# A change to a kernel

A Trainium2 kernel in raw Bass. Each change is traced through the code before it is run; then its result is given, and at the end why.

## The inputs

From the reference program:

~~~python
kernel_name = 'mk_decoder_postln_d2_seqx_r8_3e023a'
~~~

The reference program's inputs, by name, type and shape:

~~~text
x: float32 [4, 512, 128]
ctx_1024: float32 [4, 77, 128]
L0_attn_ln_gamma: float32 [128]
L0_attn_ln_beta: float32 [128]
L0_attn_Wq: float32 [128, 1024]
L0_attn_Wk: float32 [128, 1024]
L0_attn_Wv: float32 [128, 1024]
L0_attn_Wo: float32 [1024, 128]
L0_xattn_Wq: float32 [128, 1024]
L0_xattn_bq: float32 [1024]
L0_xattn_Wk: float32 [128, 1024]
L0_xattn_bk: float32 [1024]
L0_xattn_Wv: float32 [128, 1024]
L0_xattn_bv: float32 [1024]
L0_xattn_Wo: float32 [1024, 128]
L0_xattn_bo: float32 [128]
L0_xattn_ln_gamma: float32 [128]
L0_xattn_ln_beta: float32 [128]
L0_ffn_router_w: float32 [8, 128]
L0_ffn_w1: float32 [8, 512, 128]
L0_ffn_b1: float32 [8, 512]
L0_ffn_w2: float32 [8, 128, 512]
L0_ffn_b2: float32 [8, 128]
L1_attn_Wq: float32 [128, 1024]
L1_attn_Wk: float32 [128, 1024]
L1_attn_Wv: float32 [128, 1024]
L1_attn_Wg: float32 [128, 1024]
L1_attn_Wa: float32 [128, 16]
L1_attn_ba: float32 [16]
L1_attn_Wo: float32 [1024, 128]
L1_attn_gn_w: float32 [1024]
L1_attn_gn_b: float32 [1024]
L1_xattn_Wq: float32 [128, 512]
L1_xattn_Wk: float32 [128, 512]
L1_xattn_Wv: float32 [128, 512]
L1_xattn_Wo: float32 [512, 128]
L1_xattn_bo: float32 [128]
L1_ffn_Wr: float32 [128, 8]
L1_ffn_br: float32 [8]
L1_ffn_W1: float32 [8, 128, 256]
L1_ffn_b1: float32 [8, 256]
L1_ffn_W2: float32 [8, 256, 128]
L1_ffn_b2: float32 [8, 128]
~~~

## The kernel

This version passes the check below. Parts that the changes do not touch are left out, as marked.

~~~python
from contextlib import ExitStack
import concourse.bass as bass
from concourse import mybir
P = 128
ALU = mybir.AluOpType
ACT = mybir.ActivationFunctionType
AX = mybir.AxisListType.X
F32 = mybir.dt.float32
BF16 = mybir.dt.bfloat16
U32 = mybir.dt.uint32
F32R = mybir.dt.float32r
NB = 4
S = 512
NT = S // P
D = 128
# ... lines 16 to 20 left out
E = 8
# ... lines 22 to 25 left out
PB, PC, PD, PE_, PF = 4, 8, 12, 16, 20
# ... lines 27 to 50 left out
def decoder(nc, T):
    with ExitStack() as ctx:
        def sb(name, shape, dt=F32):
            return ctx.enter_context(nc.sbuf_tensor(name, shape, dt))
        sems = {}
        def sem(name):
            if name not in sems:
                sems[name] = ctx.enter_context(nc.semaphore(name))
            return sems[name]
        bank = [ctx.enter_context(nc.psum_tensor(f"bank{i}", [P, S], F32)) for i in range(8)]
# ... lines 61 to 64 left out
        res = sb("res", [P, NT, D])
        OT = sb("OT", [P, NPAIR, S])
# ... lines 67 to 103 left out
        HALF = (slice(0, DH), slice(DH, P))
# ... lines 105 to 111 left out
        after = const("after")
        block = const("block")
        iota = const("iota")
        def carve(at, n, count=1):
            return [work[:, at + i * n:at + (i + 1) * n] for i in range(count)], at + n * count
# ... lines 117 to 163 left out
        gnD, a = carve(a, 16, 8)
        (gn6,), a = carve(a, 8)
        gateD, a = carve(a, 8, 2)
# ... lines 167 to 170 left out
        def v3(ap, n):
            return ap.rearrange("p (n k) -> p n k", n=n)
# ... lines 173 to 177 left out
        Q, K, V_, GATE = range(4)
# ... lines 179 to 182 left out
        def th_buf(g):
            if g < 12:
                return thD[g % 8]
            return (thE, thD[4:8], thD[0:4], thE, thD[4:8])[(g - 12) // 4][g % 4]
        ALPHA_AT = (4, 2, 2)
# ... lines 188 to 192 left out
        def o_slot(w, p):
            if w // NB == 3:
                s = (8 * (w % NB) + p) % 12
                return OT[:, s, :] if s < 8 else oxD[s - 8]
            return OT[:, p, :]
# ... lines 198 to 204 left out
        def spread_norm(w):
            return (w + 1) // NB == 0
        def cross_tail(tail, w0, u):
            for b in range(NB - 1):
                k = u - 4 * b - 6
                if 0 <= k < 5:
                    for s in range(2 * k, 2 * k + 2):
                        tail(w0 + b, s)
# ... lines 213 to 218 stand in the diff
            return w if w < PC else w - NB
        def out_pieces(w):
            return 4 if w < NB - 1 else 1
        y_ready, yT_ready, yt_ready = sem("y_ready"), sem("yT_ready"), sem("yt_ready")
        x_ready, xTp_ready, xT_ready = sem("x_ready"), sem("xTp_ready"), sem("xT_ready")
        dve_chain, act_chain, pool_chain = sem("dve_chain"), sem("act_chain"), sem("pool_chain")
        dma_in = {k: sem("dma_" + k) for k in ("x0", "x", "small", "late", "woA",
# ... lines 226 to 231 left out
        ENDS = {0: [("a_pv", 32), ("a_o", 32)],
                1: [("B_s", 16)],
                2: [(f"M_ys{i}", 16 * len(range(i, TILES0, NY))) for i in range(NY)],
                3: [("y_ready", 11), ("d_og", 32)],
# ... lines 236 to 245 left out
        def pair(m_, b, t, k):
            i = (b * NT + t) * m_["k"] + k
            return slice(i, i + 1)
# ... lines 249 to 260 left out
        def take(pe, i, reader, value):
# ... lines 262 to 265 left out
            return bank[i]
        turn = [0]
        def take_next(pe, key, reader, value):
            i = 6 + turn[0] % 2
            turn[0] += 1
            where[key] = bank[i]
# ... lines 272 to 274 left out
        def _(sp):
# ... lines 276 to 294 left out
            def moe_tiles(m_, ph):
                rows_of = T[f"xs{ph}"].rearrange("(n p) d -> p n d", p=P)
                at = {}
                def tile_w(j):
                    J = m_["j0"] + j
                    at[j] = sp.value_load(xr[0:1, j:j + 1], min_val=0, max_val=XS_ROWS // P - 1)
                    if J >= NX:
                        sp.wait_ge(sem("M_y"), J - NX + 1)
                    sp.dma_start(slot(m_, J), T[f"w{ph}"][:, bass.ds(at[j] // (CAP // P), 1), :])\
                        .then_inc(sem(f"M_x{J % NX}"), 16)
                def tile_x(j):
                    J = m_["j0"] + j
                    sp.dma_start(xgM[J % NX], rows_of[:, bass.ds(at[j], 1), :]).then_inc(sem(f"M_x{J % NX}"), 16)
# ... lines 308 to 317 left out
            def moe_back(m_):
# ... lines 319 to 322 left out
                for b in range(NB):
                    at = (b % (4 // k)) * NT * k * D
                    if b >= 4 // k:
                        sp.wait_ge(sem("M_cb"), m_["b0"] + b - 1)
                    for i in range(k):
                        sp.dma_start(gat[:, at:at + NT * k * D].rearrange("p (t k d) -> p t k d", t=NT, k=k)[:, :, i, :],
# ... lines 329 to 343 left out
            for b in range(NB):
                if b % 2:
                    sp.wait_ge(sem("F_x"), b // 2 + 1)
                else:
                    sp.wait_ge(x_ready, PF + b // 2 + 1)
# ... lines 349 to 352 left out
        def _(pe):
            mm = nc.tensor.matmul
            def tail(w, s, last=False):
                ph = w // NB
                at = tail_steps(w)
                k, pieces = s - at[0], out_pieces(w)
                if 0 <= k < pieces and ph in (0, 1, 3, 4):
                    n = 4 if ph == 4 else 8
                    if k == 0:
                        pe.wait_ge(sem({0: "a_o", 1: "B_o", 3: "d_og", 4: "E_o"}[ph]), n * (w % NB + 1))
                        take_next(pe, ("y", w), yT_ready, yn(w) + 1)
                    for p in range(k * n // pieces, (k + 1) * n // pieces):
                        m = mm(where["y", w][:, :], out_w(ph)[:, p * P:(p + 1) * P], o_slot(w, p),
                               start=(p == 0), stop=(p == n - 1))
                    if k == pieces - 1:
                        m.then_inc(y_ready, 1)
                if s == at[1]:
                    pe.wait_ge(yT_ready, yn(w) + 1)
                    out = take_next(pe, ("yt", w), sem("sum_done"), yn(w) + 1)
                    for t in range(NT):
                        m = nc.tensor.transpose(out[:, t * P:(t + 1) * P], yT[:, t * P:(t + 1) * P], ident)
                    m.then_inc(yt_ready, 1)
                if s == at[4]:
                    turn_x(w)
            def turn_x(w):
                pe.wait_ge(x_ready, w + 1)
# ... lines 379 to 395 left out
            def a_qk(g, w, ready, done):
                b, p = g // 8, g % 8
                pe.wait_ge(sem("a_xnT"), b + 1)
                out = take_next(pe, (ready, g), sem(done), g + 1)
# ... lines 400 to 583 left out
            def moe(ph):
                m_ = MOE[ph]
                moe_logits(m_, 2)
                tail(m_["w0"] - 1, 0)
                moe_prefix(m_, 2)
                for s in range(1, 5):
                    tail(m_["w0"] - 1, s)
# ... lines 591 to 604 left out
            def d_alpha(b):
                pe.wait_ge(xT_ready, PC + b + 1)
                out = take_next(pe, ("d_al", b), sem("d_z"), b + 1)
                for t in range(NT):
                    m = mm(out[:, t * H:(t + 1) * H], xT_all[:, b, t * P:(t + 1) * P], rw[:, 16:32], start=True, stop=True)
                m.then_inc(sem("d_al"), 1)
# ... lines 611 to 623 left out
            def d_v(b, hf, t):
# ... lines 625 to 627 left out
                r, at = slice(t * P, (t + 1) * P), V_ * 1024 + hf * S
                mm(out[:, :], xh_D[b % 2][:, r], wD_high[:, at:at + S], start=True, stop=False)
                mm(out[:, :], xl_D[b % 2][:, r], wD_high[:, at:at + S], start=False, stop=False)
                mm(out[:, :], xh_D[b % 2][:, r], W1_low[:, at:at + S], start=False, stop=True).then_inc(sem("d_vp"), 1)
# ... lines 632 to 646 left out
            def d_proj(g, i):
# ... lines 648 to 650 left out
                reader = (sem("d_silu"), 2 * g + i + 1) if i < 2 else (sem("d_th"), g + 1)
                out = take_next(pe, ("d_p", g, i), *reader)
                r = slice(which * 1024 + p * P, which * 1024 + (p + 1) * P)
# ... lines 654 to 657 left out
            def d_scores(g):
                pe.wait_ge(sem("d_silu"), 2 * g + 2)
                out = [take(pe, 2 + hh, sem("d_at"), 2 * g + hh + 1) for hh in range(2)]
                for c in range(NT):
                    r = slice(c * P, (c + 1) * P)
# ... lines 663 to 679 left out
            def d_out(g):
# ... lines 681 to 683 left out
                out = take(pe, 5, sem("d_o"), g + 1)
# ... lines 685 to 688 left out
                for c in range(NT):
                    for hh in range(2):
                        at = hh * S + c * P
                        m = mm(out[hh * DH:(hh + 1) * DH, c * P:(c + 1) * P],
                               v3(vD[p // 4], NT)[:, c, (p % 4) * P + hh * DH:(p % 4) * P + (hh + 1) * DH],
                               atD[g % 3][:, at:at + P], start=False, stop=True, skip_group_check=True)
                m.then_inc(sem("d_pv"), 1)
            def d_mean(k, i):
                pe.wait_ge(sem("d_gv" if i else "d_gs"), k + 1)
                out = take_next(pe, ("d_gn", 2 * k + i), sem("d_gr"), 2 * k + i + 1)
                src = gnD[2][:, 0:4] if i else v3(gnD[0], 8)[:, 4 * (k % 2):4 * (k % 2) + 4, 0]
                mm(out[:, 0:4], block, src, start=True, stop=True).then_inc(sem("d_gp"), 1)
            def phase_d():
                loaded(pe, "D", DMA_COUNT["D"])
                turn_x(PC)
                d_alpha(0)
                for t in (0, 1):
                    d_v(0, 0, t)
                d_sums(0)
                for t in (2, 3):
                    d_v(0, 0, t)
                d_proj(0, 0)
                d_proj(0, 1)
# ... lines 712 to 718 stand in the diff
                    if g + 1 < 32:
                        d_proj(g + 1, 0)
                        d_proj(g + 1, 1)
                        d_decays(g + 1)
# ... lines 723 to 728 stand in the diff
                        d_proj(g - 1, 2)
                    if g < 32:
                        d_kturn(g)
                    if 2 <= g < 34:
                        d_out(g - 2)
                    if s in (2, 6) and g >= 6:
# ... lines 735 to 737 left out
                    if g >= 16:
                        tail(PD + b - 2, s + 8)
                    if g in TURN_AT:
                        turn_x(PC + TURN_AT[g])
                    if g < 32:
                        if b:
                            tail(PD + b - 1, s)
                        if s in (2, 3):
# ... lines 746 to 753 stand in the diff
                                d_v(b + 1, 0, 2 * s - 12)
                                d_v(b + 1, 0, 2 * s - 11)
            cross(1)
            moe(2)
            phase_d()
            cross(4)
            moe(5)
        @block_ctx.scalar
        def _(act):
            A = nc.scalar.activation
            chain = [0]
            def link(ins):
                chain[0] += 1
                ins.then_inc(act_chain, 1)
                act.wait_ge(act_chain, chain[0])
            def tail(w, s):
                ph, b = w // NB, w % NB
                at = tail_steps(w)
                if s == at[0] + out_pieces(w) - 1:
                    act.wait_ge(y_ready, yn(w) + 1)
                    if w:
                        act.wait_ge(yt_ready, yn(w))
                    src = where["y", w]
                    if ph in (1, 4):
                        A(yT[:, :], src[:, :], ACT.Identity, bias=col("bo0" if ph == 1 else "bo1")).then_inc(yT_ready, 1)
                    else:
                        A(yT[:, :], src[:, :], ACT.Copy).then_inc(yT_ready, 1)
                if s == at[4]:
                    keep_xT(w)
# ... lines 783 to 798 left out
            def a_evac(g, proj, dst, done, scale):
# ... lines 800 to 802 left out
                A(dst[g % 2], where[proj, g][:, :], ACT.Copy, scale=scale).then_inc(sem(done), 1)
# ... lines 804 to 807 left out
            def a_exp(u):
# ... lines 809 to 811 left out
                A(pA[u % 5], bank[u % 3][:, :], ACT.Exp, bias=nmax[:, u % 8:u % 8 + 1],
                  accum_out=rsum[0][:, u % 8:u % 8 + 1]).then_inc(sem("a_e"), 1)
            def a_pt(u):
# ... lines 815 to 818 left out
                A(v3(ptA[h % 4], NT)[:, :, t * P:(t + 1) * P], v3(bank[3 + u % 2][:, :], NT), ACT.Copy)\
                    .then_inc(sem("a_pt"), 1)
            def a_o(g):
# ... lines 822 to 824 left out
                A(OT[:, g % 8, :], bank[5][:, :], ACT.Copy).then_inc(sem("a_o"), 1)
# ... lines 826 to 837 left out
            for u in range(NU + 4):
                b, s, g, j = u // UNITS, u % UNITS, u // 8, u % 8
                if u < NU:
                    if b:
                        tail(b - 1, s)
# ... lines 843 to 888 left out
            def cross_o(c, b):
                n, np_ = c["n"], c["np"]
                act.wait_ge(y_ready, yn(c["w0"]) + b)
# ... lines 892 to 900 left out
            def cross_pt(c, b, t):
# ... lines 902 to 906 left out
                for q in range(nq):
                    k = nq * u + q
                    act.wait_ge(sem(n + "_t"), k + 1)
                    A(v3(ptB, H)[:, 4 * q:4 * q + 4, t * P:(t + 1) * P], v3(bank[3 + k % 2][:, :], NT), ACT.Copy)\
                        .then_inc(sem(n + "_pt"), 1)
            def cross(ph):
# ... lines 913 to 920 left out
                for u in range(NB * NT + 3):
# ... lines 922 to 924 left out
                    if u < NT:
                        for s in range(3 * u, 3 * u + 3):
                            tail(w0 - 1, s)
                    cross_tail(tail, w0, u)
# ... lines 929 to 943 left out
            def moe(ph):
# ... lines 945 to 947 left out
                for s in range(5):
                    tail(m_["w0"] - 1, s)
                moe_exp(m_, 3)
                enter(act, ph)
                for j in range(m_["tiles"]):
# ... lines 953 to 956 left out
                    for f in range(ft):
                        at = ft * P + f
                        i = A(hTM[J % 3][:, f * P:(f + 1) * P], bank[J % 3][:, f * P:(f + 1) * P], m_["func"],
                              bias=slot(m_, J)[:, at:at + 1])
# ... lines 961 to 969 left out
            def d_softplus(b):
                act.wait_ge(sem("d_az"), b + 1)
                link(A(spD[2], spD[1], ACT.Exp, scale=-1.0))
                A(spD[2], spD[2], ACT.Ln, bias=1.0).then_inc(sem("d_ln"), 1)
# ... lines 974 to 984 left out
            def d_decays(g):
# ... lines 986 to 990 left out
                A(elD[g % 3], bank[0][:, :], ACT.Exp, scale=-1.0).then_inc(sem("d_el"), 1)
# ... lines 992 to 995 left out
                for hh in range(2):
                    act.wait_ge(sem("d_la"), 2 * g + hh + 1)
                    for c in range(NT):
                        k = c * H + 2 * p + hh
                        i = A(dmD[g % 2][:, (NT * hh + c) * P:(NT * hh + c + 1) * P], bank[1 - hh][:, c * P:(c + 1) * P],
                              ACT.Exp, scale=-1.0, bias=lcD[b % 2][:, k:k + 1])
                    i.then_inc(sem("d_dm"), 1)
            def d_tanh(g, i):
# ... lines 1004 to 1009 left out
                else:
                    act.wait_ge(sem("d_gp_"), g + 1)
                    if 8 <= g < 12:
                        act.wait_ge(sem("d_og"), g - 7)
                    elif g >= 16:
                        act.wait_ge(sem("d_og"), g - 11)
                    elif g == 12:
                        act.wait_ge(sem("M_cb"), NB)
                    A(th_buf(g), src, ACT.Tanh, scale=0.5).then_inc(sem("d_th"), 1)
            def d_o(g):
                act.wait_ge(sem("d_pv"), g + 1)
                act.wait_ge(sem("d_bs"), g + 1)
                if g >= 12:
                    act.wait_ge(y_ready, yn(PD) + (g - 12) // 8 + 1)
                elif g == 0:
                    act.wait_ge(y_ready, PB + 4)
                A(o_slot(PD + g // 8, g % 8), bank[5][:, :], ACT.Copy).then_inc(sem("d_o"), 1)
# ... lines 1027 to 1033 left out
            def d_affine(k, pairs):
                act.wait_ge(sem("d_AB"), k + 1)
                act.wait_ge(sem("d_o"), 4 * k + 4)
                b, p0 = k // 2, 4 * (k % 2)
                for i in pairs:
                    o = o_slot(PD + b, p0 + i)
                    A(o, o, ACT.Identity, scale=gateD[k % 2][:, i:i + 1], bias=gateD[k % 2][:, 4 + i:5 + i])\
                        .then_inc(sem("d_on"), 1)
            def phase_d():
                enter(act, 3)
                keep_xT(PC)
                d_softplus(0)
                for t in range(NT):
                    d_v(0, 0, t)
                d_kdec(0)
# ... lines 1049 to 1055 stand in the diff
                        d_tanh(g + 1, 1)
# ... lines 1057 to 1068 stand in the diff
                        keep_xT(PC + TURN_AT[g])
                    if g < 32:
                        if b:
                            tail(PD + b - 1, s)
                        if s in (2, 3):
# ... lines 1074 to 1081 stand in the diff
                            if s in (6, 7):
                                d_v(b + 1, 0, 2 * s - 12)
                                d_v(b + 1, 0, 2 * s - 11)
                d_affine(7, (0, 1, 2, 3))
            cross(1)
            moe(2)
            phase_d()
# ... lines 1089 to 1091 left out
        def _(dve):
            V = nc.vector
            chain = [0]
            def link(ins):
                chain[0] += 1
                ins.then_inc(dve_chain, 1)
                dve.wait_ge(dve_chain, chain[0])
            def ln_stats(src):
                for t in range(NT):
                    i = V.bn_stats(bn[:, t, :], src[:, t, :])
                link(i)
                for t in range(NT):
                    i = V.bn_aggr(mv[:, t, :], bn[:, t, :])
                link(i)
                link(V.tensor_scalar(lnv[:, 0, :], mv[:, :, 1], EPS, None, ALU.add))
            def rsqrt(var, tmp, y):
                link(V.tensor_scalar(y.bitcast(U32), var.bitcast(U32), -0.5, 1597463007.0, ALU.mult, ALU.add))
                for _ in range(3):
                    link(V.tensor_tensor(tmp, y, y, ALU.mult))
                    link(V.scalar_tensor_tensor(out=tmp, in0=tmp, scalar=-0.5, in1=var, op0=ALU.mult, op1=ALU.mult))
                    link(V.scalar_tensor_tensor(out=y, in0=tmp, scalar=1.5, in1=y, op0=ALU.add, op1=ALU.mult))
            def ln_rstd():
                rsqrt(lnv[:, 0, :], lnv[:, 2, :], lnv[:, 1, :])
            def ln_apply(src, dst, rstd=True):
                if rstd:
                    ln_rstd()
                for t in range(NT):
                    i = V.tensor_scalar(dst[:, t, :], src[:, t, :], mv[:, t, 0:1], lnv[:, 1, t:t + 1],
                                        ALU.subtract, ALU.mult)
                return i
            def tail(w, s):
                ph, b = w // NB, w % NB
                at = tail_steps(w)
                x = x_all[:, 4 * b:4 * b + 4, :]
# ... lines 1126 to 1135 stand in the diff
                    if s == at[1] + 2:
                        ln_rstd()
                    if s == at[2]:
                        ln_apply(res, x, rstd=False).then_inc(x_ready, 1)
                elif ph == 1:
                    if s == at[2]:
                        ln_rstd()
                        gain = rows[:, ROWS["xg"][0]:ROWS["xg"][1]]
                        for t in range(NT):
                            i = V.scalar_tensor_tensor(out=res[:, t, :], in0=res[:, t, :], scalar=mv[:, t, 0:1], in1=gain,
                                                       op0=ALU.subtract, op1=ALU.mult)
                        link(i)
                        dve.wait_ge(sem("B_xb"), b + 1)
                        for t in range(NT):
                            i = V.scalar_tensor_tensor(out=res[:, t, :], in0=res[:, t, :], scalar=lnv[:, 1, t:t + 1],
                                                       in1=xb[:, t * D:(t + 1) * D], op0=ALU.mult, op1=ALU.add)
                        i.then_inc(sem("B_sum2"), 1)
                    if s == at[3]:
                        dve.wait_ge(sem("B_sum2"), b + 1)
                        ln_stats(res)
                        ln_apply(res, x).then_inc(x_ready, 1)
                elif s == at[2]:
                    ln_apply(res, x).then_inc(x_ready, 1)
            def split_rows(src, n, dst, read):
                link(V.tensor_copy(dst[0:n, :], src))
                V.tensor_tensor(spl_r[0:n, :], src, dst[0:n, :], ALU.subtract).then_inc(sem(read[0]), 1)
# ... lines 1162 to 1164 left out
                return V.tensor_tensor(dst[64:64 + n, :], spl_r[0:n, :], spl_m[0:n, :], ALU.subtract)
            def a_max(u):
# ... lines 1167 to 1169 left out
                V.tensor_reduce(nmax[:, u % 8:u % 8 + 1], bank[u % 3][:, :], AX, ALU.max, negate=True)\
                    .then_inc(sem("a_mx"), 1)
            def a_norm(u):
                r = slice(u % 8, u % 8 + 1)
# ... lines 1174 to 1178 left out
            ln_stats(x_all[:, 0:4, :])
            ln_apply(x_all[:, 0:4, :], v3(xn, NT)).then_inc(sem("a_xn"), 1)
# ... lines 1181 to 1188 left out
            for u in range(NU + 1):
# ... lines 1190 to 1194 left out
                if u < NU:
                    if b:
                        tail(b - 1, s)
                    if u == 22:
                        loaded(dve, "x", DMA_COUNT["x"])
                    if b + 1 < NB and s == 23:
                        ln_stats(x_all[:, 4 * b + 4:4 * b + 8, :])
                    if b + 1 < NB and s == 24:
                        ln_rstd()
                    if b + 1 < NB and s == 25:
                        dve.wait_ge(sem("a_xnp"), b + 1)
                        ln_apply(x_all[:, 4 * b + 4:4 * b + 8, :], v3(xn, NT), rstd=False).then_inc(sem("a_xn"), 1)
            def cross_k(c):
# ... lines 1208 to 1210 left out
                for p in range(c["np"]):
                    dve.wait_ge(sem(n + "_kp"), p + 1)
                    src = where[n + "k", p]
                    for hh in range(2):
                        r = slice(hh * DH, (hh + 1) * DH)
                        s_ = src[r, 0:NB * C].rearrange("p (b c) -> p b c", b=NB)
                        if c["bias"]:
                            i = V.tensor_scalar(kd[r, p, :, hh, :], s_, col("bk", p)[r, :], None, ALU.add)
# ... lines 1219 to 1221 left out
            def cross_sub(c, b, t):
# ... lines 1223 to 1227 left out
                for q, k in parts:
                    i = V.tensor_reduce(m[:, 6 * q:6 * q + 2 * k], v3(bank[q][:, 0:2 * k * C], 2 * k), AX, ALU.max)
# ... lines 1230 to 1232 left out
                for q, k in parts:
                    i = V.tensor_tensor(v3(pB[u % 3][:, 0:H * C], H)[:, 6 * q:6 * q + 2 * k, :], v3(bank[q][:, 0:2 * k * C], 2 * k),
                                        m[:, 6 * q:6 * q + 2 * k].unsqueeze(2).to_broadcast([P, 2 * k, C]), ALU.subtract)
                i.then_inc(sem(n + "_sub"), 1)
            def cross_norm(c, b, t):
# ... lines 1238 to 1243 left out
                link(V.tensor_reduce(statB[2][:, 0:hs], p, AX, ALU.add))
                V.reciprocal(statB[3 + u % 3][:, 0:hs], statB[2][:, 0:hs]).then_inc(sem(n + "_r"), 1)
            def cross(ph):
# ... lines 1247 to 1252 left out
                for u in range(NB * NT + 3):
# ... lines 1254 to 1258 left out
                    if u < NT:
                        for s in range(3 * u, 3 * u + 3):
                            tail(w0 - 1, s)
                    cross_tail(tail, w0, u)
# ... lines 1263 to 1270 left out
            def split_to(high, low, src):
                link(V.tensor_copy(high, src))
                return V.tensor_tensor(low, src, high.bitcast(F32), ALU.subtract)
            def moe_route1(m_, b):
# ... lines 1275 to 1278 left out
                if n == "C":
# ... lines 1280 to 1284 left out
                    V.tensor_tensor(lnv[:, 3, :], rt[:, 1, :, 1], rt[:, 1, :, 0], ALU.subtract).then_inc(sem("M_d"), 1)
# ... lines 1286 to 1289 left out
                else:
                    br = rows[:, ROWS["br"][0]:ROWS["br"][1]].unsqueeze(1).to_broadcast([P, 4, 8])
                    V.tensor_tensor(lg, src, br, ALU.add).then_inc(sem("M_lg"), 1)
                    dve.wait_ge(sem("M_lg"), m_["b0"] + b + 1)
                    link(V.tensor_reduce(rt[:, 3, :, 0], lg, AX, ALU.max))
                    V.tensor_tensor(rt[:, 1, :, :], lg, bc(rt[:, 3, :, 0:1]), ALU.subtract).then_inc(sem("M_d"), 1)
# ... lines 1296 to 1327 left out
            def moe_rank(m_, b):
# ... lines 1329 to 1333 left out
                for t in range(NT):
                    at = (NT * b + t) * E
                    link(V.tensor_tensor(run[:, at + E:at + 2 * E], run[:, at:at + E], src[:, n + t * E:n + (t + 1) * E], ALU.add))
                V.tensor_tensor(am[:, :], src[:, 0:n], run[:, b * n:(b + 1) * n], ALU.add).then_inc(sem("M_prer"), 1)
# ... lines 1338 to 1344 left out
                V.tensor_scalar(per_pair(s1, m_, b), to, -1.0, None, ALU.add).then_inc(sem("M_idx"), 1)
            def moe_map(m_):
# ... lines 1347 to 1364 left out
                V.tensor_tensor(xr[:, 0:n], row[:, 0:n], const("tile")[:, 0:n], ALU.add).then_inc(sem("M_xi"), 1)
            def moe(ph):
# ... lines 1367 to 1379 left out
                for j in range(n + 3):
# ... lines 1381 to 1386 left out
                    if j >= 3:
# ... lines 1388 to 1392 left out
                        V.scalar_tensor_tensor(out=idM[i % NY], in0=x[:, D:D + 1], scalar=ej[:, j - 3:j - 2], in1=x[:, D + 1:D + 2],
                                               op0=ALU.not_equal, op1=ALU.add)
                        V.tensor_tensor(yM[i % NY], bank[3 + i % 2][:, 0:D], slot(m_, i)[:, ft * P + ft:ft * P + ft + D], ALU.add)\
# ... lines 1396 to 1401 left out
            def close_two(m_, b):
                x = x_all[:, 4 * b:4 * b + 8, :]
                dve.wait_ge(x_ready, m_["w0"])
                for i in range(2):
                    dve.wait_ge(sem(f"M_g{b + i}"), 48)
                    for t in range(NT):
                        at = (b + i) * NT + t
                        j = V.scalar_tensor_tensor(out=x[:, NT * i + t, :], in0=gathered(m_, b + i, t, 0), scalar=wk[:, at:at + 1],
                                                   in1=x[:, NT * i + t, :], op0=ALU.mult, op1=ALU.add)
                link(j)
                for t in range(2 * NT):
                    j = V.bn_stats(bn2[:, t, :], x[:, t, :])
                link(j)
                for t in range(2 * NT):
                    j = V.bn_aggr(mv2[:, t, :], bn2[:, t, :])
                link(j)
                va, y, tmp, nb = (ln2[:, b // 2, i, :] for i in range(4))
                link(V.tensor_scalar(va, mv2[:, :, 1], EPS, None, ALU.add))
                rsqrt(va, tmp, y)
# ... lines 1421 to 1423 left out
                for t in range(NT):
                    j = V.tensor_scalar(x[:, t, :], x[:, t, :], y[:, t:t + 1], nb[:, t:t + 1], ALU.mult, ALU.add)
                j.then_inc(x_ready, 1)
            def close_x(m_, b):
                close_sum(m_, b)
                ln_stats(res)
                ln_apply(res, x_all[:, 4 * b:4 * b + 4, :]).then_inc(x_ready, 1)
            def close_step(m_, b, part):
                if part == 0:
                    close_sum(m_, b)
                elif part == 1:
                    ln_stats(res)
                    ln_rstd()
                elif part == 2:
                    ln_apply(res, x_all[:, 4 * b:4 * b + 4, :], rstd=False).then_inc(x_ready, 1)
            def close_sum(m_, b):
                x = x_all[:, 4 * b:4 * b + 4, :]
                w = per_pair(wk, m_, b)
                dve.wait_ge(x_ready, m_["w0"] + b)
                dve.wait_ge(sem(f"M_g{b}"), 32 + 16 * (m_["b0"] // NB))
                for k in range(m_["k"]):
                    for t in range(NT):
                        i = V.scalar_tensor_tensor(out=res[:, t, :], in0=gathered(m_, b, t, k), scalar=w[:, t, k:k + 1],
                                                   in1=(res if k else x)[:, t, :], op0=ALU.mult, op1=ALU.add)
# ... lines 1448 to 1457 left out
            def d_split_w(i):
                which, half = D_SPLITS[i]
                r = slice(which * 1024 + half * S, which * 1024 + (half + 1) * S)
                split_to(wD_high[:, r], W1_low[:, r], W1[:, r]).then_inc(sem("d_ws"), 1)
            def d_z(b):
                dve.wait_ge(sem("d_al"), b + 1)
                ba = rows[:, ROWS["ba"][0]:ROWS["ba"][1]].unsqueeze(1).to_broadcast([P, NT, H])
                V.tensor_tensor(v3(spD[0], NT), v3(where["d_al", b][:, 0:64], NT), ba, ALU.add).then_inc(sem("d_z"), 1)
                dve.wait_ge(sem("d_z"), b + 1)
                link(V.tensor_scalar(spD[1], spD[0], -1.0, None, ALU.mult))
                V.tensor_tensor(spD[1], spD[1], spD[0], ALU.max).then_inc(sem("d_az"), 1)
            def d_sp(b):
                dve.wait_ge(sem("d_ln"), b + 1)
                V.scalar_tensor_tensor(out=spD[3], in0=spD[0], scalar=0.0, in1=spD[2], op0=ALU.max, op1=ALU.add)\
# ... lines 1472 to 1477 left out
            def d_silu(g, i):
# ... lines 1479 to 1487 left out
                V.scalar_tensor_tensor(out=out, in0=th, scalar=1.0, in1=where["d_p", g, i][:, :],
                                       op0=ALU.add, op1=ALU.mult).then_inc(sem("d_silu"), 1)
            def d_kd(g):
# ... lines 1491 to 1496 left out
                V.tensor_tensor(kdD[g % 2].rearrange("p (c h d) -> p c h d", c=NT, h=2),
                                bank[4][:, :].rearrange("p (c h d) -> p c h d", c=NT, h=2), kdec, ALU.mult)\
                    .then_inc(sem("d_kd"), 1)
            def d_at(g):
# ... lines 1501 to 1503 left out
                for hh in range(2):
                    dve.wait_ge(sem("d_dm"), 2 * g + hh + 1)
                    r = slice(hh * S, (hh + 1) * S)
                    V.scalar_tensor_tensor(out=atD[g % 3][:, r], in0=bank[2 + hh][:, :], scalar=0.25, in1=dmD[g % 2][:, r],
                                           op0=ALU.mult, op1=ALU.mult).then_inc(sem("d_at"), 1)
            def d_st(g):
# ... lines 1510 to 1515 left out
                link(V.scalar_tensor_tensor(out=st, in0=v3(bank[4][:, 0:3 * P], NT - 1), scalar=0.25 * DH, in1=own,
                                            op0=ALU.mult, op1=ALU.mult))
                for c in (1, 2):
                    i = V.scalar_tensor_tensor(out=st[:, c, :], in0=st[:, c - 1, :], scalar=el[:, c * P + P - 1:c * P + P],
                                               in1=st[:, c, :], op0=ALU.mult, op1=ALU.add)
                    if c == 1:
                        link(i)
# ... lines 1523 to 1531 stand in the diff
                dve.wait_ge(sem("d_gp"), 2 * k + 1)
                if k >= 2:
                    dve.wait_ge(sem("d_AB"), k - 1)
                r = slice(4 * (k % 2), 4 * (k % 2) + 4)
                V.tensor_copy(gnD[7][:, r], where["d_gn", 2 * k][:, 0:4]).then_inc(sem("d_gr"), 1)
            def d_var(k):
                dve.wait_ge(sem("d_gp"), 2 * k + 2)
                r = slice(4 * (k % 2), 4 * (k % 2) + 4)
                va = gnD[3][:, r]
# ... lines 1541 to 1546 stand in the diff
                    dve.wait_ge(sem("d_on"), 4 * k + i + 1)
                    o = o_slot(PD + b, p0 + i)
                    V.scalar_tensor_tensor(out=o, in0=th_buf(4 * k + i), scalar=1.0, in1=o, op0=ALU.add, op1=ALU.mult)\
                        .then_inc(sem("d_og"), 1)
            def phase_d():
                enter(dve, 3)
                dve.wait_ge(sem("d_zero"), 1)
                loaded(dve, "D", DMA_COUNT["D"])
                d_split_x(0)
                d_split_w(0)
                d_z(0)
                d_split_w(1)
                d_sp(0)
                d_split_w(2)
# ... lines 1561 to 1567 stand in the diff
                    if g + 1 < 32:
                        d_silu(g + 1, 0)
# ... lines 1570 to 1598 stand in the diff
            phase_d()
            cross(4)
            moe(5)
        @block_ctx.gpsimd
        def _(pool):
            G = nc.gpsimd
            chain = [0]
            def link(ins):
                chain[0] += 1
                ins.then_inc(pool_chain, 1)
                pool.wait_ge(pool_chain, chain[0])
            link(G.memset(gat[:, :], 0.0))
            loaded(pool, "small", DMA_COUNT["small"])
            def blank(i):
                G.tensor_scalar(v3(gat[:, 0:16 * XW], 16)[:, :, D + 1], const("slot")[:, 0:16],
                                float(2 * NB * S + 2048 * i), None, ALU.add).then_inc(sem("zeroed"), 1)
            blank(0)
            G.memset(run[:, 0:E], 0.0).then_inc(sem("zeroed"), 1)
            for u in range(NB * UNITS):
# ... lines 1618 to 1621 left out
                G.tensor_tensor(pA[u % 5], pA[u % 5], rsum[1][:, u % 8:u % 8 + 1].to_broadcast([P, S]), ALU.mult)\
                    .then_inc(sem("a_n"), 1)
            def tail(w, s):
                b = w % NB
                if w // NB == 1 and s == tail_steps(w)[0]:
                    pool.wait_ge(x_ready, b + 1)
                    loaded(pool, "zero", DMA_COUNT["zero"])
                    if b:
                        pool.wait_ge(sem("B_sum2"), b)
                    shift = rows[:, ROWS["xb"][0]:ROWS["xb"][1]].unsqueeze(1).to_broadcast([P, NT, D])
                    G.tensor_tensor(v3(xb, NT), x_all[:, 4 * b:4 * b + 4, :], shift, ALU.add).then_inc(sem("B_xb"), 1)
            def cross(ph):
# ... lines 1634 to 1641 left out
                link(G.memset(kd[0:DH, 0:c["np"], :, 1, :], 0.0))
                G.memset(kd[DH:P, 0:c["np"], :, 0, :], 0.0).then_inc(sem(n + "_zero"), 1)
                if ph == 1:
                    enter(pool, ph)
                G.memset(vcB[DH:P, :], 0.0).then_inc(sem(n + "_zero"), 1)
                pool.wait_ge(sem(n + "_zero"), 2)
                for i in range(3):
                    z = G.memset(pB[i][:, 2 * c["np"] * C:2 * c["np"] * C + P - C], 0.0)
                z.then_inc(sem(n + "_zero"), 1)
                hs = 2 * c["np"]
                for u in range(NB * NT + 3):
                    if 1 <= u < NB * NT + 1:
# ... lines 1654 to 1656 left out
                        G.tensor_tensor(p, p, statB[3 + i][:, 0:hs].unsqueeze(2).to_broadcast([P, hs, C]), ALU.mult)\
                            .then_inc(sem(n + "_n"), 1)
                    cross_tail(tail, c["w0"], u)
                    if u == 15:
                        moe_scatter(MOE[ph + 1], 0)
            def moe_scatter(m_, b):
# ... lines 1663 to 1665 left out
                for t in range(NT):
                    for k in range(m_["k"]):
                        G.indirect_dma_start(T["xs2" if m_["n"] == "C" else "xs5"],
                                             bass.IndirectOffsetOnAxis(s1[:, pair(m_, b, t, k)], 0),
                                             x_ext[:, 4 * b + t, :], None).then_inc(sem("M_sc"), 16)
            def moe(ph):
                m_ = MOE[ph]
                tail(m_["w0"] - 1, 0)
# ... lines 1674 to 1677 left out
                for j in range(m_["tiles"]):
                    J = m_["j0"] + j
                    pool.wait_ge(sem("M_y"), J + 1)
                    G.indirect_dma_start(T["yt"], bass.IndirectOffsetOnAxis(idM[J % NY], 0), yM[J % NY], None)\
                        .then_inc(sem(f"M_ys{J % NY}"), 16)
            def phase_d():
                enter(pool, 3)
                G.memset(lselD, 0.0).then_inc(sem("d_zero"), 1)
# ... lines 1686 to 1692 stand in the diff
                    link(G.tensor_tensor(spl_r[0:H, :], spl_r[0:H, :], dst[0:H, :], ALU.subtract))
                    link(G.tensor_copy(spl_m[0:H, :], spl_r[0:H, :]))
                    link(G.tensor_copy(dst[32:32 + H, :], spl_m[0:H, :]))
                    G.tensor_tensor(dst[64:64 + H, :], spl_r[0:H, :], spl_m[0:H, :], ALU.subtract).then_inc(sem("d_lsel"), 1)
                    pool.wait_ge(sem("d_lsel"), b + 1)
                def deviation(k):
                    pool.wait_ge(sem("d_gr"), 2 * k + 1)
                    r = slice(4 * (k % 2), 4 * (k % 2) + 4)
                    own, v = v3(gnD[0], 8)[:, r, 0], gnD[2][:, 0:4]
                    link(G.tensor_tensor(v, own, gnD[7][:, r], ALU.subtract))
                    link(G.tensor_tensor(v, v, v, ALU.mult))
                    G.tensor_tensor(v, v, v3(gnD[0], 8)[:, r, 1], ALU.add).then_inc(sem("d_gv"), 1)
                def gate(k):
                    pool.wait_ge(sem("d_gr"), 2 * k + 2)
                    r = slice(4 * (k % 2), 4 * (k % 2) + 4)
                    va, y, t = gnD[3][:, r], gnD[6][:, r], gnD[4][:, 0:4]
                    for _ in range(3):
                        link(G.tensor_tensor(t, y, y, ALU.mult))
                        link(G.tensor_tensor(t, t, va, ALU.mult))
                        link(G.tensor_scalar(t, t, -0.5, 1.5, ALU.mult, ALU.add))
                        link(G.tensor_tensor(y, y, t, ALU.mult))
                    A_, B_ = gateD[k % 2][:, 0:4], gateD[k % 2][:, 4:8]
# ... lines 1715 to 1733 stand in the diff
                        pool.wait_ge(sem("d_el"), g + 1)
# ... lines 1735 to 1752 stand in the diff
            cross(4)
            moe(5)
def kernel(**inputs):
    import numpy as np
    import concourse.bacc as bacc
    from concourse.bass_utils import run_bass_kernel_spmd
    I = {k: np.asarray(v) for k, v in inputs.items()}
# ... lines 1760 to 1801 left out
    for ph in (2, 5):
# ... lines 1803 to 1808 left out
~~~

## The check

Each version is built for the chip and then run in the instruction-level simulator with its race detector on. The run must end, and the outputs must be finite and agree with the reference within bounds. A version can fail by a data race, a semaphore race, a deadlock, NaN or inf, wrong values, a read of memory that it has not written, or a refusal by the build. The simulator fills memory that was never written with NaN and refuses most reads of bytes that still belong to an earlier tile. The race detector takes semaphore waits and drains, with what follows from them, as order. Queue order serves between TensorE's matmuls and transposes, except in the row-tile case below; on another engine it does not order a compute instruction's write after an earlier compute instruction's read, whatever the distance. It also counts as data races, when nothing orders them, two engines on one PSUM bank and 32-partition quadrant, reads included; two matmuls from different row tiles of one tiling mode into one bank and quadrant; and two Pool instructions in which different Q7 cores both read or both write the same 16 partitions, the cores being counted from each operand's start partition. A wait on an engine's compute instruction covers its earlier compute instructions. Most reads of SBUF or PSUM bytes last written under another tensor's name are refused, padding included.

## Change 1, to the kernel above

~~~diff
--- before.py
+++ after.py
@@ -213,6 +213,8 @@
         def tail_steps(w):
             if w // NB in (1, 4) and w % NB < NB - 1:
                 return (0, 2, 4, 6, 8)
+            if w // NB == 3 and w % NB < NB - 1:
+                return (6, 7, 12, 12, 12)
             return TAIL[(w + 1) // NB]
         V_STEPS = ((49, 51, 57, 59), (17, 19, 25, 27))
         def yn(w):
@@ -712,7 +714,7 @@
                 d_decays(0)
                 d_decay_to(0, 0)
                 d_decay_to(0, 1)
-                for g in range(32 + 4):
+                for g in range(32 + 5):
                     b, s = g // 8, g % 8
                     if 1 <= g <= 32:
                         d_state(g - 1)
@@ -723,6 +725,8 @@
                         d_decay_to(g + 1, 0)
                     if g < 32:
                         d_scores(g)
+                    if g < 32 and b + 1 < NB and s == ALPHA_AT[b]:
+                        d_alpha(b + 1)
                     if g + 1 < 32:
                         d_decay_to(g + 1, 1)
                     if 1 <= g <= 32:
@@ -746,8 +750,6 @@
                             d_v(b, 1, 2 * s - 4)
                             d_v(b, 1, 2 * s - 3)
                         if b + 1 < NB:
-                            if s == ALPHA_AT[b]:
-                                d_alpha(b + 1)
                             if s == SUMS_AT[b]:
                                 d_sums(b + 1)
                             if s in (6, 7):
@@ -1049,7 +1051,7 @@
                 d_tanh(0, 0)
                 d_tanh(0, 1)
                 d_decays(0)
-                for g in range(32 + 4):
+                for g in range(32 + 5):
                     b, s = g // 8, g % 8
                     if g + 1 < 32:
                         d_tanh(g + 1, 0)
@@ -1057,12 +1059,14 @@
                         d_decays(g + 1)
                     if 1 <= g <= 32:
                         d_tanh(g - 1, 2)
-                    if 2 <= g < 34:
-                        d_o(g - 2)
+                    if g < 32 and b + 1 < NB and s == ALPHA_AT[b]:
+                        d_softplus(b + 1)
                     if s in (0, 4) and g >= 8:
                         d_affine((g - 8) // 4, (0, 1))
                     if s in (1, 5) and g >= 8:
                         d_affine((g - 8) // 4, (2, 3))
+                    if 2 <= g < 34:
+                        d_o(g - 2)
                     if g >= 16:
                         tail(PD + b - 2, s + 8)
                     if g in TURN_AT:
@@ -1074,8 +1078,6 @@
                             d_v(b, 1, 2 * s - 4)
                             d_v(b, 1, 2 * s - 3)
                         if b + 1 < NB:
-                            if s == ALPHA_AT[b]:
-                                d_softplus(b + 1)
                             if s == SUMS_AT[b]:
                                 d_rows(b + 1)
                                 d_kdec(b + 1)
@@ -1126,10 +1128,18 @@
                 if s == at[1]:
                     dve.wait_ge(yt_ready, yn(w) + 1)
                     V.tensor_tensor(res[:, :, :], x, v3(where["yt", w][:, :], NT), ALU.add).then_inc(sem("sum_done"), 1)
-                    if not spread_norm(w):
+                    if not spread_norm(w) and not (ph == 3 and b < NB - 1):
                         dve.wait_ge(sem("sum_done"), yn(w) + 1)
                         ln_stats(res)
-                if spread_norm(w):
+                if ph == 3 and b < NB - 1:
+                    if s == at[1] + 1:
+                        dve.wait_ge(sem("sum_done"), yn(w) + 1)
+                        ln_stats(res)
+                    if s == at[2] - 1:
+                        ln_rstd()
+                    if s == at[2]:
+                        ln_apply(res, x, rstd=False).then_inc(x_ready, 1)
+                elif spread_norm(w):
                     if s == at[1] + 1:
                         dve.wait_ge(sem("sum_done"), yn(w) + 1)
                         ln_stats(res)
@@ -1523,9 +1533,9 @@
                 i.then_inc(sem("d_st"), 1)
             def d_stats(g):
                 dve.wait_ge(sem("d_pv"), g + 1)
-                V.bn_stats(gn6[:, 0:6], bank[5][:, :]).then_inc(sem("d_bs"), 1)
+                V.bn_stats(gnD[5][:, 6 * (g % 2):6 * (g % 2) + 6], bank[5][:, :]).then_inc(sem("d_bs"), 1)
                 dve.wait_ge(sem("d_bs"), g + 1)
-                i = V.bn_aggr(v3(gnD[0], 8)[:, g % 8, :], gn6[:, 0:6])
+                i = V.bn_aggr(v3(gnD[0], 8)[:, g % 8, :], gnD[5][:, 6 * (g % 2):6 * (g % 2) + 6])
                 if g % 4 == 3:
                     i.then_inc(sem("d_gs"), 1)
             def d_spread(k):
@@ -1541,6 +1551,14 @@
                 link(V.tensor_scalar(va, where["d_gn", 2 * k + 1][:, 0:4], EPS, None, ALU.add))
                 V.tensor_scalar(gnD[6][:, r].bitcast(U32), va.bitcast(U32), -0.5, 1597463007.0, ALU.mult, ALU.add)\
                     .then_inc(sem("d_gr"), 1)
+            def d_last_gate(k):
+                r = slice(4 * (k % 2), 4 * (k % 2) + 4)
+                dve.wait_ge(sem("d_gr"), 2 * k + 2)
+                rsqrt(gnD[3][:, r], gnD[4][:, 4:8], gnD[6][:, r])
+                A_, B_ = gateD[k % 2][:, 0:4], gateD[k % 2][:, 4:8]
+                link(V.tensor_tensor(A_, gnD[1][:, r], gnD[6][:, r], ALU.mult))
+                link(V.tensor_tensor(B_, gnD[7][:, r], A_, ALU.mult))
+                V.tensor_tensor(B_, gnD[1][:, 8 + r.start:8 + r.stop], B_, ALU.subtract).then_inc(sem("d_AB"), 1)
             def d_gated(k, pairs):
                 b, p0 = k // 2, 4 * (k % 2)
                 for i in pairs:
@@ -1561,7 +1579,7 @@
                 d_lsel(0)
                 d_silu(0, 0)
                 d_silu(0, 1)
-                for g in range(32 + 4):
+                for g in range(32 + 5):
                     b, s = g // 8, g % 8
                     if 1 <= g <= 32:
                         d_st(g - 1)
@@ -1570,29 +1588,33 @@
                         d_silu(g + 1, 1)
                     if g < 32:
                         d_at(g)
+                        if b + 1 < NB and s == ALPHA_AT[b]:
+                            d_z(b + 1)
                         d_kd(g)
                         if b + 1 < NB and s == ALPHA_AT[b] + 1:
                             d_sp(b + 1)
                     for i in SPLITS_AT.get(g, ()):
                         d_split_w(i)
-                    if s == 5 and b + 1 < NB:
+                    if s == (4 if b else 5) and b + 1 < NB:
                         d_split_x(b + 1)
+                    if s in (1, 5) and g >= 9:
+                        d_gated((g - 9) // 4, (0, 1))
+                    if s in (2, 6) and g >= 9:
+                        d_gated((g - 9) // 4, (2, 3))
+                    if g >= 16:
+                        tail(PD + b - 2, s + 8)
                     if 2 <= g < 34:
                         d_stats(g - 2)
                     if s in (2, 6) and g >= 6:
                         d_spread((g - 6) // 4)
                     if s in (3, 7) and g >= 7:
                         d_var((g - 7) // 4)
-                    if g >= 16:
-                        tail(PD + b - 2, s + 8)
                     if g in CLOSE_AT:
                         close_step(MOE[2], *CLOSE_AT[g])
                     if g < 32:
                         if b:
                             tail(PD + b - 1, s)
-                        if b + 1 < NB:
-                            if s == ALPHA_AT[b]:
-                                d_z(b + 1)
+                d_last_gate(7)
                 d_gated(7, (0, 1, 2, 3))
             cross(1)
             moe(2)
@@ -1686,7 +1708,6 @@
                 gn_w, gn_b = (cols[:, COLS[n][0]:COLS[n][0] + 8] for n in ("gn_w", "gn_b"))
                 link(G.tensor_scalar(gnD[1][:, 0:8], gn_w, 0.5, None, ALU.mult))
                 link(G.tensor_scalar(gnD[1][:, 8:16], gn_b, 0.5, None, ALU.mult))
-                done = {}
                 def rows_of(b):
                     pool.wait_ge(sem("d_LTr"), b + 1)
                     dst = lsel_b[b % 2]
@@ -1715,19 +1736,7 @@
                     link(G.tensor_tensor(A_, gnD[1][:, r], y, ALU.mult))
                     link(G.tensor_tensor(B_, gnD[7][:, r], A_, ALU.mult))
                     G.tensor_tensor(B_, gnD[1][:, 8 + r.start:8 + r.stop], B_, ALU.subtract).then_inc(sem("d_AB"), 1)
-                def plus_one(g):
-                    pool.wait_ge(sem("d_th"), g + 1)
-                    G.tensor_scalar(th_buf(g), th_buf(g), 1.0, None, ALU.add).then_inc(pool_chain, 1)
-                    chain[0] += 1
-                    done[g] = chain[0]
-                def gated(k, pairs):
-                    b, p0 = k // 2, 4 * (k % 2)
-                    for i in pairs:
-                        pool.wait_ge(sem("d_on"), 4 * k + i + 1)
-                        o = o_slot(PD + b, p0 + i)
-                        pool.wait_ge(pool_chain, done[4 * k + i])
-                        G.tensor_tensor(o, o, th_buf(4 * k + i), ALU.mult).then_inc(sem("d_og"), 1)
-                for g in range(32 + 4):
+                for g in range(32 + 5):
                     b, s = g // 8, g % 8
                     if g < 32:
                         pool.wait_ge(sem("d_silu"), 2 * g + 1)
@@ -1735,18 +1744,12 @@
                         if g >= 3:
                             pool.wait_ge(sem("d_pv"), g - 2)
                         G.tensor_tensor(qeD[g % 3], qTD[g % 2], elD[g % 3], ALU.mult).then_inc(sem("d_qe"), 1)
-                    if 2 <= g < 30:
-                        plus_one(g - 2)
                     if b + 1 < NB and s == SUMS_AT[b]:
                         rows_of(b + 1)
                     if s in (2, 6) and g >= 6:
                         deviation((g - 6) // 4)
-                    if s in (3, 7) and g >= 7:
+                    if s in (3, 7) and 7 <= g < 32:
                         gate((g - 7) // 4)
-                    if s in (0, 4) and g >= 8:
-                        gated((g - 8) // 4, (0, 1))
-                    if s in (1, 5) and g >= 8:
-                        gated((g - 8) // 4, (2, 3))
             cross(1)
             moe(2)
             phase_d()
~~~

### Trace

1. The diff, hunk by hunk.
- `tail_steps`: windows 12 to 14 get `(6, 7, 12, 12, 12)`.
- PE: loop `range(32 + 5)`; `d_alpha(b+1)` moves to just after `d_scores(g)` (banks 6/7, sem `d_al`).
- ACT: `range(32 + 5)`; `d_softplus` moves earlier; `d_o(g-2)` moves below the two `d_affine` lines.
- DVE `tail`: phase 3 gets a spread norm (`res`, `lnv`, `x_ready`).
- `d_stats`: `gn6` becomes `gnD[5]`, two 6-wide halves.
- New `d_last_gate(k)`: `gnD[1,3,4,6,7]`, `gateD`, sem `d_AB`.
- DVE loop: `range(32 + 5)`; `d_z`, `d_split_x`, `tail` move; `d_gated` for k 0..6 comes in; `d_last_gate(7)` precedes `d_gated(7, ...)`.
- Pool: `done`, `plus_one` and `gated` go; `gate` is limited to `g < 32`; `range(32 + 5)`.

2. Tail steps. Window 14 runs `tail(PD + b - 1, s)` for g = 24..31 (steps 0..7) and `tail(PD + b - 2, s + 8)` from g = 32. Step 12 needs s = 4, b = 4, so g = 36. That explains 37 trips. Window 12: `y` at g = 14, transposes at g = 15, `ln_apply` at g = 20. `ph == 3 and b < NB - 1` selects the spread branch, whose `at[1] + 1` is 8, `at[2] - 1` is 11, and 12. Stats, rstd and apply occur once each.

3. Does PE at g = 14 deadlock on `d_og >= 8`? `d_gated(1, (2, 3))` has g = 14, (14-9)//4 = 1, and sits in DVE's step before `d_stats(12)`. Its `d_on` comes from `d_affine(1, (2, 3))` at ACT g = 13. `d_AB` 2 comes from `gate(1)` at g = 11. ACT's `d_o(12)` at step 14 waits on `y_ready` for window 12, which PE issues at the end of step 14 after `d_out(12)`, whose bank 5 needs only `d_o(11)`. No cycle in the printed lines.

4. `d_alpha` moved ahead of the same step's `turn_x(PC + TURN_AT[g])`. For b = 0 it is at g = 4, and waits `xT_ready` 10. Whether `TURN_AT` turns that block before g = 4 is in a left-out line, so it decides nothing here. On the bank side, at g = 4 the alpha takes the bank of `d_proj(5, 0)`, whose reader `d_silu(5, 0)` opens DVE's step. `d_z(1)` follows `d_at(4)`, which needs `d_scores(4)` and the decays of step 3. ACT's `d_softplus(1)` waits `d_az` from that. It closes.

5. `gnD[5]`. Halves 0:6 and 6:12 fit the 16 columns. Is `bn_stats(g)` ordered after `bn_aggr(g-2)`, which read the same half? `dve.wait_ge(sem("d_bs"), g + 1)` on `bn_stats(g-1)` lies between them, and covers earlier DVE instructions. It closes, and each half is written before `bn_aggr` reads it.

6. Removing `plus_one`. `d_gated` computes `(th + 1) * o` from the raw tanh, so the value is the same. The raw `th` was written by ACT at step 4k+i+1, before `d_affine(k)` of step 4k+8; the `d_on` wait covers it. Reuse waits, `d_og >= g - 7` and `g - 11`, still name the reader, which is now DVE. For g = 8, ACT's step 9 waits `d_og >= 1`, given by `d_gated(0, (0, 1))` at DVE step 9, which needs only `d_on` from ACT step 8. Fine.

7. Gate counts. Pool's `gate` runs at g = 7, 11, ..., 31: k = 0..6, seven increments of `d_AB`. `d_last_gate(7)` gives the eighth. Can the eighth come before the seventh? DVE has already waited in `d_gated(6)` for `d_on` 25..28, which ACT gives after `d_AB >= 7`. Ordered. `d_var(7)` at g = 35 gives `d_gr` 16, so `d_last_gate` does not block.

8. The extra trip, g = 36, b = 4, s = 4, on each engine. Conditions with `s in (2, 6)`, `(3, 7)`, `(1, 5)` do not fire. On ACT this one does:
`if s in (0, 4) and g >= 8: d_affine((g - 8) // 4, (0, 1))`.
(36 - 8)//4 = 7, so `d_affine(7, (0, 1))` runs inside the loop. With the old range the last trip was g = 35, s = 3, and this never happened. The line is unchanged context in the hunk, without an upper limit.

9. After ACT's loop stands, unchanged, `d_affine(7, (0, 1, 2, 3))`. So pairs 28 and 29 get the affine twice. Does the in-loop call hang? It waits `d_AB >= 8` and `d_o >= 32`. DVE's g = 36 work is `tail(14, 12)` with no dependence on this ACT step, so it reaches `d_last_gate(7)`, and the wait is met. No hang here.

10. What the second affine meets. `o_slot(15, 4)` is index (24 + 4) % 12 = 4, `OT[:, 4, :]`; pair 5 is `OT[:, 5, :]`. `d_on` is 28 after k = 6. The in-loop call brings 29 and 30. DVE's `d_gated(7, ...)` waits `d_on >= 29` for pair 4 and then reads and writes `OT[:, 4, :]` in place. ACT's post-loop affine also reads and writes `OT[:, 4, :]`; its waits, `d_AB >= 8` and `d_o >= 32`, were already met, and neither depends on the `d_og` of `d_gated(7, ...)`. Is there another wait between? The step's `tail(14, 12)` runs `keep_xT(14)`, tied to PE's `turn_x(14)` and thus to `x_ready` 15, which DVE gives before `d_gated(7)`. So DVE's access and ACT's second affine on slot 4 stay unordered: a data race.

11. The counts shift too. The second affine on pair 4 brings `d_on` to 31, which is what DVE's wait for pair 6 (`4*7 + 2 + 1 = 31`) wants. DVE may then read and write the slot of pair 6 while ACT's own affine on it is still to come. Likewise 32 for pair 7. In total 34 increments come where 32 are meant. All of them are on ACT, in order, so it is the data that is unordered.

12. Values would be wrong as well, since gate scale and shift apply twice to pairs 28 and 29, but the unordered accesses are met earlier than a comparison of outputs.

13. Weighing: the doubled `d_affine(7, (0, 1))` is certain on every schedule, because the trip count and condition are static. Its first sign is the ACT against DVE conflict on `OT` slots 4 to 7. The unseen `TURN_AT` is a lesser uncertainty that could give a deadlock. The forecast is a data race.

Verdict before the run: it fails with a data race (chance of passing: 4 in 100).

### Result

The version failed with a data race.

~~~text
RaceCondition: Single-core race (core 0)
READ(OT) without proper synchronization with prior op WRITE(OT) which is Activation instruction #1482, but this READ is only synchronized with Activation instructions through #1481.
Prior Instruction I-14133 : ACT Activation wait:S[d_o]>=32 out=[dt.float32@OT_set+2048:[[4096, 128], [1, 512]]] in=[dt.float32@OT_set+2048:[[4096, 128], [1, 512]], dt.float32@work_set+24596:[[25376, 128], [1, 1]], dt.float32@work_set+24592:[[25376, 128], [1, 1]], 0] func=ActivationFunctionType.Identity  update:S[d_on]++1
Current Instruction I-14139 : ACT Activation wait:S[d_o]>=32 out=[dt.float32@OT_set+2048:[[4096, 128], [1, 512]]] in=[dt.float32@OT_set+2048:[[4096, 128], [1, 512]], dt.float32@work_set+24596:[[25376, 128], [1, 1]], dt.float32@work_set+24592:[[25376, 128], [1, 1]], 0] func=ActivationFunctionType.Identity  update:S[d_on]++1
~~~

## Trying a fix

Steps 8 and 9 found it: I-14133 is the `d_affine(7, (0, 1))` of trip 36, I-14139 the post-loop repeat. Element offset 2048 is `OT[:, 4, :]`. The message names ACT's own unordered read after write, not step 10's DVE pair. The in-loop call needs an upper limit.

~~~diff
--- before.py
+++ after.py
@@ -1062,5 +1062,5 @@
                     if g < 32 and b + 1 < NB and s == ALPHA_AT[b]:
                         d_softplus(b + 1)
-                    if s in (0, 4) and g >= 8:
+                    if s in (0, 4) and 8 <= g < 36:
                         d_affine((g - 8) // 4, (0, 1))
                     if s in (1, 5) and g >= 8:
~~~

With `g < 36` the loop serves k = 0 to 6 and the post-loop call serves pairs 28 to 31 once, so `d_on` ends at 32 and each wait of `d_gated(7, ...)` names its own affine. Trip 36 keeps its `tail(14, 12)` on every engine. The other printed conditions do not fire there by mistake. What remains is a fault in the later phases or in left-out lines, such as a clash over `res` or `gnD[5]`; that seems small. Chance of passing: 87 in 100.

The patched version passed the check.

The pass confirms that the early call was the only fault the check finds; the patched version was not run on a chip. The patch cures it and gives up no part of the change. By the printed lines, the post-loop call could instead have been cut to `(2, 3)`, keeping the in-loop call of trip 36; that version was not run. The forecast's "`tail(14, 12)` on every engine" is false: Pool's `phase_d` calls no `tail`; PE, ACT and DVE do.

## Why change 1 failed

The deciding rule comes from the check and the message: only waits and drains order a same-engine read after a write here. Before change 1 only the range kept the line safe: its last s in (0, 4) was g = 32.

A chip would be harmed too (not run): the code applies scale and bias twice to two pairs, and lets `d_on` reach 31 and 32 before the affines of pairs 30 and 31.

The trace in hindsight. Steps 8 and 9 decided it. Step 13 is false in "Its first sign is the ACT against DVE conflict": the message names ACT against ACT on slot 4. Step 4 is false in "`d_silu(5, 0)` opens DVE's step": `d_st(3)` comes before it at g = 4. The ACT against DVE conflict of steps 10 and 11 follows from the printed waits, but the message does not report it; the patched version lacks it, because each pair then has one affine and `d_on` ends at 32. The doubt over `TURN_AT`, which rested on a left-out line, is settled by the patched version: no deadlock.

To carry over. When a loop gains a trip, evaluate every unchanged condition in its body at the new index, above all those with no upper limit. Check whether code after the loop already does the same work.
